# A change to a kernel

A Trainium2 kernel in raw Bass. Each change is traced through the code before it is run; then its result is given, and at the end why.

## The inputs

From the reference program:

~~~python
kernel_name = 'mk_macaron_d2_jaxref_r8_ed6a13'
~~~

The reference program's inputs, by name, type and shape:

~~~text
L0_attn_x: float32 [4, 256, 256]
L0_attn_Wq: float32 [2048, 256]
L0_attn_Wk: float32 [512, 256]
L0_attn_Wv: float32 [512, 256]
L0_attn_Wo: float32 [256, 2048]
L0_ffn_w_gate_up: float32 [2048, 256]
L0_ffn_w_down: float32 [256, 1024]
L1_attn_W_qkv: float32 [768, 256]
L1_attn_W_o: float32 [256, 256]
L1_ffn_gate_w: float32 [8, 256]
L1_ffn_w_gate: float32 [8, 256, 176]
L1_ffn_w_up: float32 [8, 256, 176]
L1_ffn_w_down: float32 [8, 176, 256]
L1_ffn_sw_gate: float32 [256, 704]
L1_ffn_sw_up: float32 [256, 704]
L1_ffn_sw_down: float32 [704, 256]
L1_ffn_shared_gate_w: float32 [256, 1]
~~~

## The kernel

This version passes the check below. Parts that the changes do not touch are left out, as marked.

~~~python
import math
from contextlib import ExitStack
import concourse.bass as bass
from concourse import mybir
P = 128
D = 256
KD = D // P
NB = 4
S = 256
TOK = NB * S
TT = TOK // P
HALF = TOK // 2
TPH = HALF // P
UPH = 2
INTER = 1024
JF = INTER // P
E, I_EXP, I_SH = 8, 176, 704
# ... lines 18 to 33 left out
NS0 = 2 * H0
RU = KV0 + H0
H1, DH1 = 16, 16
# ... lines 37 to 46 left out
SP = 2.0 ** 10
A_N, B_N, C_N, D_N = GLU + D, 4 * D, GLU, D
F32, F16, BF16, I32 = mybir.dt.float32, mybir.dt.float16, mybir.dt.bfloat16, mybir.dt.int32
# ... lines 50 to 60 left out
def macaron(nc, x_in, wa_in, wb_in, wc_in, wd_in, wg_in, rope0_in, rope1_in, mask_in, idf_in,
            tri_in, sel_in, out):
    ds = bass.ds
    ctx = ExitStack()
    with ctx:
        def sb(name, shape, dt):
            return ctx.enter_context(nc.sbuf_tensor(name, shape, dt))
        def sem(name):
            return ctx.enter_context(nc.semaphore(name))
        WA = sb("WA", [P, A_N * (JF + 1)], F32)
        WB = sb("WB", [P, B_N * (JF + 1)], F32)
# ... lines 72 to 85 left out
        XN = sb("XN", [P, NB, 2, ROW], F32)
# ... lines 87 to 91 left out
        T2 = sb("T2", [P, 2, HALF], F32)
        T3 = sb("T3", [P, HALF], F32)
        NK0 = 2 * KV0 * HALF
        KVR = sb("KVR", [P, NK0 + 2 * TT * KV0 * P], F16)
# ... lines 96 to 104 stand in the diff
        QT0 = ARENA[:, 2560:3584].bitcast(F16).rearrange("p (a s n) -> p a s n", a=2, s=2)
        HH = ARENA[:, 0:1024].bitcast(F16).rearrange("p (a s n) -> p a s n", a=2, s=2)
        PR1 = ARENA[:, 0:1152].rearrange("p (a n) -> p a n", a=3)
        PT1 = ARENA[:, 1152:3456].bitcast(F16).rearrange("p (a s n) -> p a s n", a=6, s=2)
        ROUT = sb("ROUT", [P, 1536], F32)
        RC = ROUT[:, 0:512].rearrange("p (a t e f) -> p a t e f", a=2, t=TPH, e=E)
        RL = ROUT[:, 512:576].rearrange("p (t n) -> p t n", t=TPH)
        RE = ROUT[:, 576:832].rearrange("p (a t n) -> p a t n", a=4, t=TPH)
# ... lines 113 to 134 left out
        K128 = sb("K128", [P, E], F32)
        K1024 = sb("K1024", [P, E], F32)
        ST = sb("ST", [P, 2, 4, 2], F32)
# ... lines 138 to 145 stand in the diff
        XTB = WA[:, 5900:6412].bitcast(F16).rearrange("p (a s k t) -> p a s k t", a=2, s=2, k=KD)
        HTB = WA[0:KH, 6412:6924].bitcast(F16).rearrange("p (a s k t) -> p a s k t", a=2, s=2, k=2)
        YG = [w[:, 6928:8976].rearrange("p (u t k n) -> p u t k n", u=UPH, t=2, k=2) for w in (WA, WB)]
# ... lines 149 to 163 left out
        PS = ctx.enter_context(nc.psum_tensor("PS", [P, 8, 512], F32))
# ... lines 165 to 175 left out
        w_scaled, w_lo_pool = sem("w_scaled"), sem("w_lo_pool")
        w_hi, w_lo, wg_hi, wg_lo = (sem(n) for n in ("w_hi", "w_lo", "wg_hi", "wg_lo"))
        x_sum, bn_half, bn_done = sem("x_sum"), sem("bn_half"), sem("bn_done")
        var_scaled, rstd_done, xn_done = sem("var_scaled"), sem("rstd_done"), sem("xn_done")
        turned, turned_hi, turned_lo = sem("turned"), sem("turned_hi"), sem("turned_lo")
        gate_done, up_done = sem("gate_done"), sem("up_done")
        tanh_done, gated, up_mul = sem("tanh_done"), sem("gated"), sem("up_mul")
        hid_hi, hid_lo, down_done = sem("hid_hi"), sem("hid_lo"), sem("down_done")
# ... lines 184 to 189 left out
        gathered = [sem(f"gathered{i}") for i in range(NB)]
        xb_in = [sem(f"xb_in{i}") for i in range(3)]
        yb_out = [sem(f"yb_out{i}") for i in range(3)]
# ... lines 193 to 197 left out
        v_in, v_hi, v_lo = sem("v_in"), sem("v_hi"), sem("v_lo")
        scores, max_done, shift_done = sem("scores"), sem("max_done"), sem("shift_done")
# ... lines 200 to 206 stand in the diff
        scores1, shift1_done, shifted1 = (sem(n) for n in ("scores1", "shift1_done", "shifted1"))
        exp1_done, pt1_hi, pt1_lo = (sem(n) for n in ("exp1_done", "pt1_hi", "pt1_lo"))
        pv1_done, recip1_done, o1_done, proj1_done = (sem(n) for n in ("pv1_done", "recip1_done", "o1_done", "proj1_done"))
        block = ctx.enter_context(nc.Block())
        def after(eng, semaphore, count):
            if not isinstance(count, int) or count > 0:
                eng.wait_ge(semaphore, count)
# ... lines 214 to 221 left out
        def turn_count(n, u):
            return UPH * TURNS.index((n, u // UPH)) + u % UPH
        def norm_count(n, u):
            return UPH * NORMS.index((n, u // UPH)) + u % UPH
        def steps_before(f, hf):
            return STEPS[f] + hf * TILES[f]
        def y_ready(eng, phase, u):
            hf = u // UPH
            if phase in GLU_OF:
                f = GLU_OF.index(phase)
                eng.wait_ge(down_done, steps_before(f, hf) + TILES[f])
            elif phase == 1:
                eng.wait_ge(proj_done, NS0 * hf + NS0 - 1 + u % UPH)
# ... lines 235 to 238 left out
        def rows(f, j):
            return slice(0, P // 2 if last_tile(f, j) else P)
        def weights(f):
# ... lines 242 to 248 stand in the diff
            return SIDE if (n, hf) == (6, 0) else 2 * hf
        def y_tiles(u, phase=None):
# ... lines 251 to 270 left out
        ORDER = [("a", j) for j in range(JF)] + [("b", j) for j in range(JF)]
# ... lines 272 to 276 left out
        READY_C, W_ALL = ORDER.index(("d", 0)), len(ORDER)
# ... lines 278 to 285 left out
        def wait_split(eng, count):
            eng.wait_ge(w_lo, count)
            eng.wait_ge(w_lo_pool, count)
# ... lines 289 to 308 left out
        def run_glu(eng, f, hf, step, side, parts=(0, 99)):
# ... lines 310 to 326 left out
        def slot_total(i, m):
            return len([g for g in range(NBK * (m + 1)) if g % 3 == i])
# ... lines 329 to 344 left out
        def qkv_bank(t):
            return SIDE if t >= TPH else 4 + t % 2
        def v_bank(t):
            return SIDE + 1 if t >= TPH else t % 2
# ... lines 349 to 356 stand in the diff
            r = rows(f, j)
            return T3[r, :] if low_on_pool(f, hf, j) else PS[r, up_bank(f, a), :]
# ... lines 359 to 361 left out
        def _(sp):
# ... lines 363 to 365 left out
            sp.dma_start(WA[:, A_N:2 * A_N], wa_in[:, 0:A_N]).then_inc(dma_a[0], 16)
            sp.dma_start(WA[:, 2 * A_N:3 * A_N], wa_in[:, A_N:2 * A_N]).then_inc(dma_a[1], 16)
            sp.dma_start(X[:, TPH:, :], x3[:, TPH:, :]).then_inc(dma_x[1], 16)
            sp.dma_start(WA[:, 3 * A_N:4 * A_N], wa_in[:, 2 * A_N:3 * A_N]).then_inc(dma_a[2], 16)
            sp.dma_start(WA[:, 4 * A_N:5 * A_N], wa_in[:, 3 * A_N:4 * A_N]).then_inc(dma_a[3], 16)
            sp.dma_start(WA[:, 5 * A_N:], wa_in[:, 4 * A_N:]).then_inc(dma_a[4], 16)
            for dst, src in ((ROPE0, rope0_in), (ROPE1, rope1_in), (TRI, tri_in)):
                sp.dma_start(dst.ap(), src).then_inc(dma_const, 16)
            sp.dma_start(WB[:, B_N:], wb_in).then_inc(dma_b[0], 16)
# ... lines 375 to 381 left out
            for table in XS:
                t3 = table.rearrange("(a p) d -> p a d", p=P)
                sp.dma_start(t3[:, :, 0:D + 1], ROUT[:, 0:D + 1].rearrange("p (o n) -> p o n", o=1)
                             .broadcast_to([P, ROWS // P, D + 1])).then_inc(dma_z, 16)
                sp.dma_start(t3[:, :, D + 1:ROW], FREE[:, :].rearrange("p (a o) -> p a o", o=1),
                             allow_slow_non_contiguous=True).then_inc(dma_z, 16)
            sp.wait_ge(proj_done, 2 * NS0)
# ... lines 389 to 415 left out
        def _(pool):
            pl = nc.gpsimd
# ... lines 418 to 423 left out
            def turn(n, hf, units=range(UPH)):
                for u in (UPH * hf + i for i in units):
                    c = norm_count(n, u)
                    pool.wait_ge(bn_done, 2 * c + 2)
                    pl.tensor_scalar(RSTD[:, u, 0, :], MV[:, u, :, 1], SX ** -2, EPS * SX ** -2,
                                     ALU.mult, ALU.add).then_inc(var_scaled, 1)
                    pool.wait_ge(var_scaled, c + 1)
                    pl.tensor_tensor(RSTD[:, u, 1, :], RSTD[:, u, 0, :], NHALF[:, :],
                                     ALU.pow).then_inc(rstd_done, 1)
            def split(c, raw, hi, lo, back):
# ... lines 434 to 438 left out
                pl.tensor_tensor(r, r, by.broadcast_to(list(r.shape)), ALU.mult).then_inc(w_scaled, 1)
                pool.wait_ge(w_scaled, c + 1)
                pl.tensor_tensor(share(lo, 1), r, share(hi, 1), ALU.subtract).then_inc(w_lo_pool, 1)
            def glu_step(f, hf, j, a):
# ... lines 443 to 445 left out
                if low_on_pool(f, hf, j):
                    pool.wait_ge(hid_hi, st + 1)
                    r = rows(f, j)
                    pl.tensor_tensor(HH[r, a, 1, :], T3[r, :], HH[r, a, 0, :], ALU.subtract).then_inc(hid_lo, 1)
# ... lines 450 to 458 left out
            def scatter(n, hf, tiles=range(TPH)):
                m = ROUTED.index((n, hf)) // 2
                pool.wait_ge(dma_z, 64)
                pool.wait_ge(idx_done, ROUTED.index((n, hf)) + 1)
# ... lines 463 to 467 left out
            def results(m, b):
                g = NBK * m + b
                pool.wait_ge(ye_copied, g + 1)
# ... lines 471 to 476 stand in the diff
                pl.memset(VB1[:, 0, :, :, DH1:], 1.0).then_inc(ones_set, 1)
                pool.wait_ge(ones_set, 1)
                pl.memset(VB1[:, 1, :, :, DH1:], 0.0).then_inc(ones_set, 1)
                pool.wait_ge(ones_set, 2)
            def rope_sine(r, a):
                pool.wait_ge(rope_swap, 2 * r + 2)
                t2 = T2[:, a, :].rearrange("p (b t) -> p b t", b=2)
                pl.tensor_tensor(t2, t2, ROPE0[:, 1:2, :].broadcast_to([P, 2, S]), ALU.mult).then_inc(rope_sin, 1)
            def rope_add(r, a):
                pool.wait_ge(rope_cos, r + 1)
                pool.wait_ge(rope_sin, r + 1)
                pl.tensor_tensor(T1[:, a, :], T1[:, a, :], T2[:, a, :], ALU.add).then_inc(rope_sum, 1)
            def step0(hf, p, x):
# ... lines 490 to 498 left out
                pl.tensor_tensor(pr, pr, rs.broadcast_to([P, 2, S]), ALU.mult).then_inc(norm_done, 1)
# ... lines 500 to 514 left out
            def rotated1(t):
                a = t % 2
                pool.wait_ge(rope1_mul, 3 * t + 3)
                pl.tensor_tensor(T1[:, a, :], T1[:, a, :], T2[:, a, :], ALU.add).then_inc(rope1_sum, 1)
            def q1_low(t):
                a = t % 2
                pool.wait_ge(qk1_hi, 2 * t + 1)
                t4 = T1[:, a, :].rearrange("p (h o n) -> p h o n", o=1, n=DH1)
                q4 = QK1[:, a, 0:H1, :].rearrange("p h (c s n) -> p h c s n", c=2, s=2)
                pl.tensor_tensor(q4[:, :, :, 1, :], t4[:, 0:H1].broadcast_to([P, H1, 2, DH1]),
                                 q4[:, :, :, 0, :], ALU.subtract).then_inc(qk1_lo, 1)
            def k1_low(t):
                a = t % 2
                pool.wait_ge(qk1_hi, 2 * t + 2)
                t4 = T1[:, a, :].rearrange("p (h o n) -> p h o n", o=1, n=DH1)
                k4 = QK1[:, a, H1:, :].rearrange("p h (s c n) -> p h s c n", c=2, s=2)
                pl.tensor_tensor(k4[:, :, 1, :, :], t4[:, H1:].broadcast_to([P, H1, 2, DH1]),
                                 k4[:, :, 0, :, :], ALU.subtract).then_inc(qk1_lo, 1)
            def attention1():
                rotated1(0)
                rotated1(1)
                q1_low(0)
                k1_low(0)
# ... lines 538 to 559 stand in the diff
                        q1_low(TPH + Q_AT.index(w - 5))
                    if w - 6 in Q_AT:
                        k1_low(TPH + Q_AT.index(w - 6))
                    if w == OUT_AT + 6:
# ... lines 564 to 567 left out
            pl.memset(ROUT[:, 0:D + 1], 0.0).then_inc(rows_zero, 1)
            pl.iota(IOT[:, :], [[1, 32]], base=0, channel_multiplier=0).then_inc(iota_done, 1)
            pl.iota(IDP[:, :], [[2 * P, ROWS // P + TT]], base=0, channel_multiplier=2).then_inc(iota_done, 1)
# ... lines 571 to 579 left out
            for i in range(NBK + 2):
                if 2 <= i < 18 and i % 2 == 0:
# ... lines 582 to 589 stand in the diff
            for b in range(NBK):
                results(1, b)
        @block.scalar
        def _(act):
            sc = nc.scalar
# ... lines 595 to 597 left out
            def split(c, raw, hi, lo, back):
                after(act, w_lo, c - back + 1)
                after(act, w_lo_pool, c - back + 1)
                sc.activation(hi, raw, ACT.Copy, scale=SW).then_inc(w_hi, 1)
            def turn_high(n, hf):
                for u in range(UPH * hf, UPH * hf + UPH):
                    act.wait_ge(turned, turn_count(n, u) + 1)
                    sc.activation(XT[:, 0, :, u * S:(u + 1) * S],
                                  PS[:, turn_bank(n, u), :].rearrange("p (k t) -> p k t", k=KD),
                                  ACT.Copy).then_inc(turned_hi, 1)
            def routing(n, hf):
                m = ROUTED.index((n, hf))
                act.wait_ge(route_diff, m + 1)
                sc.activation(RE[:, 1, :, 0:E], RE[:, 0, :, 0:E], ACT.Exp).then_inc(route_act, 1)
                sc.activation(RE[:, 1, :, E:GATES], RL[:, :, E:GATES], ACT.Tanh, scale=0.5).then_inc(route_act, 1)
# ... lines 613 to 615 left out
            def glu_gate(f, hf, j, a):
# ... lines 617 to 628 left out
                sc.activation(T1[r, 0, :], PS[r, GATE[a], :], ACT.Tanh, scale=0.5 / (SX * SW)).then_inc(tanh_done, 1)
                if last_tile(f, j):
                    sc.activation(T1[r, 1, :], PS[P // 2:, GATE[a], :], ACT.Copy).then_inc(up_done, 1)
# ... lines 632 to 653 left out
            def step0(hf, p, x):
                st, r = NS0 * hf + 4 * p + x, RU * hf + KV0 + 2 * p
                more, before = not (isinstance(p, int) and p >= P0 - 1), not (isinstance(p, int) and p in (0, P0))
                if lagged(p, x, 2, P0):
                    act.wait_ge(pt_done, st - 1)
                    after(act, pv_done, st - 3)
                    bank = odd_bank(hf) + 1 if x % 2 else 6
                    sc.activation(PT0[:, x % 2, 0, :], PS[:, bank, :], ACT.Copy, scale=SP).then_inc(pt_hi, 1)
                if lagged(p, x, 0, P0):
                    act.wait_ge(shift_done, st + 1)
                    bank = odd_bank(hf) if x % 2 else 5
# ... lines 665 to 713 left out
            def values1_high(t):
                act.wait_ge(v1_in, t + 1)
                sc.activation(VB1[:, 0, t, :, 0:DH1], PS[:, v_bank(t), 0:D].rearrange("p (h n) -> p h n", n=DH1),
                              ACT.Copy, scale=SQ / (SX * SW)).then_inc(v1_hi, 1)
            def qk1_high(t):
                a = t % 2
                act.wait_ge(rope1_sum, t + 1)
                after(act, k1_turned, t - 1)
                t4 = T1[:, a, :].rearrange("p (h o n) -> p h o n", o=1, n=DH1)
                q4 = QK1[:, a, 0:H1, :].rearrange("p h (c s n) -> p h c s n", c=2, s=2)
                k4 = QK1[:, a, H1:, :].rearrange("p h (s c n) -> p h s c n", c=2, s=2)
                sc.activation(q4[:, :, :, 0, :], t4[:, 0:H1].broadcast_to([P, H1, 2, DH1]),
                              ACT.Copy).then_inc(qk1_hi, 1)
                sc.activation(k4[:, :, 0, :, :], t4[:, H1:].broadcast_to([P, H1, 2, DH1]),
                              ACT.Copy).then_inc(qk1_hi, 1)
# ... lines 729 to 739 stand in the diff
                    act.wait_ge(xb_turned, g + 1)
                    after(act, gu_done, g - 1)
                    sc.activation(XTB[:, g % 2, 0], PS[:, TXB, 0:2 * P].rearrange("p (k t) -> p k t", k=KD),
                                  ACT.Copy).then_inc(xtb_hi, 1)
# ... lines 744 to 755 left out
                def hidden_high(b):
# ... lines 757 to 759 left out
                    sc.activation(HTB[:, g % 2, 0], PS[0:KH, THB, 0:2 * P].rearrange("p (k t) -> p k t", k=2),
                                  ACT.Copy).then_inc(htb_hi, 1)
# ... lines 762 to 774 left out
            def attention1():
# ... lines 776 to 778 left out
                qk1_high(1)
                values1_high(2)
                values1_high(3)
                for t in range(2):
# ... lines 783 to 794 stand in the diff
                    after(act, pv1_done, w - 5)
                    sc.activation(PT1[:, w % 6, 0, :], PS[:, bank, 0:384], ACT.Exp, bias=LNSP[:, :],
                                  scale=SC1 / SQ ** 2).then_inc(pt1_hi, 1)
                    after(act, pt1_lo, w - 2)
                    sc.activation(PR1[:, w % 3, :], PS[:, bank, 0:384], ACT.Exp, bias=LNSP[:, :],
                                  scale=SC1 / SQ ** 2).then_inc(exp1_done, 1)
                    if w in V_AT:
                        values1_high(TPH + V_AT.index(w))
                    if w - 4 in Q_AT:
# ... lines 804 to 814 stand in the diff
            sc.activation(LNSP2[:, :], LNSP[:, :], ACT.Tanh).then_inc(table, 1)
            act.wait_ge(dma_a[0], 16)
            split(*split_a(0))
            turn_high(0, 0)
            act.wait_ge(dma_wg, 16)
            sc.activation(WGS[:, 0, :, :], WGR[:, :, :], ACT.Copy, scale=SW).then_inc(wg_hi, 1)
# ... lines 821 to 846 left out
        def _(dve):
# ... lines 848 to 865 left out
            def combine(m, u):
# ... lines 867 to 873 left out
                ins.then_inc(x_sum, 1)
            def add_phase(phase, u):
# ... lines 876 to 879 left out
                v.scalar_tensor_tensor(X[:, 2 * u:2 * u + 2, :], y_tiles(u, phase), Y_SCALE[phase],
                                       X[:, 2 * u:2 * u + 2, :], ALU.mult, ALU.add).then_inc(x_sum, 1)
            def turn_add(n, u):
                if n:
                    add_phase(n - 1 if n < 5 else 4, u)
            def turn_variance(n, u):
                c, phase = norm_count(n, u), n - 1 if n < 5 else 4
                if n:
                    dve.wait_ge(x_sum, phase * NB + u + 1)
                else:
                    dve.wait_ge(dma_x[u // UPH], 16)
                for t in range(2):
                    v.bn_stats(BST[:, u, t, :], X[:, 2 * u + t, :]).then_inc(bn_half, 1)
                dve.wait_ge(bn_half, 2 * c + 2)
                for t in range(2):
                    v.bn_aggr(MV[:, u, t, :], BST[:, u, t, :]).then_inc(bn_done, 1)
            def turn_stats(n, hf, units=range(UPH)):
                for u in (UPH * hf + i for i in units):
                    turn_add(n, u)
                    turn_variance(n, u)
            def turn_norm(n, hf, units=range(UPH)):
                if n == 4:
                    dve.wait_ge(scattered[hf], 16 * 2 * TPH)
                for u in (UPH * hf + i for i in units):
                    dve.wait_ge(rstd_done, norm_count(n, u) + 1)
                    for t in range(2):
                        v.tensor_scalar(XN[:, u, t, 0:D], X[:, 2 * u + t, :], MV[:, u, t, 0:1],
                                        RSTD[:, u, 1, t:t + 1], ALU.subtract, ALU.mult).then_inc(xn_done, 1)
            def turn_low(n, hf):
                for u in range(UPH * hf, UPH * hf + UPH):
                    dve.wait_ge(turned_hi, turn_count(n, u) + 1)
                    v.tensor_tensor(XT[:, 1, :, u * S:(u + 1) * S],
                                    PS[:, turn_bank(n, u), :].rearrange("p (k t) -> p k t", k=KD),
                                    XT[:, 0, :, u * S:(u + 1) * S], ALU.subtract).then_inc(turned_lo, 1)
# ... lines 914 to 916 left out
                ins.then_inc(route, 1)
                dve.wait_ge(route, made[0])
# ... lines 919 to 925 stand in the diff
                dve.wait_ge(logits, at)
                link(v.tensor_scalar(RL[:, :, 0:GATES], PS[:, route_bank(n, hf), 0:TPH * 16].rearrange("p (t n) -> p t n", t=TPH)
                                     [:, :, 0:GATES], 1 / (SX * SW), None, ALU.mult))
# ... lines 929 to 941 stand in the diff
                                     KB[:, 0:2].rearrange("p (k o q) -> p k o q", o=1, q=1)
                                     .broadcast_to([P, 2, TPH, E]), ALU.is_equal))
            def routing_slots(n, hf):
                at = ROUTED.index((n, hf)) + 1
# ... lines 946 to 979 left out
            def routing_weights(n, hf):
                dve.wait_ge(route_act, 2 * ROUTED.index((n, hf)) + 2)
# ... lines 982 to 1099 left out
            def step0(hf, p, x):
                st, r = NS0 * hf + 4 * p + x, RU * hf + KV0 + 2 * p
                more, before = not (isinstance(p, int) and p >= P0 - 1), not (isinstance(p, int) and p in (0, P0))
                if lagged(p, x, 0, P0):
                    dve.wait_ge(scores, st + 1)
                    bank = odd_bank(hf) if x % 2 else 5
# ... lines 1106 to 1118 left out
                if lagged(p, x, 2, P0):
                    dve.wait_ge(pt_hi, st - 1)
                    bank = odd_bank(hf) + 1 if x % 2 else 6
# ... lines 1122 to 1171 left out
            def rotate1(t):
                a = t % 2
                dve.wait_ge(qk1_in, t + 1)
                after(dve, qk1_lo, 2 * t - 2)
                ps = PS[:, qkv_bank(t), :]
                p2, t2 = (x.rearrange("p (h n e) -> p h n e", n=DH1 // 2, e=2) for x in (ps, T2[:, a, :]))
                sn = ROPE1[:, t % 2:t % 2 + 1, 1, :].rearrange("p o (n e) -> p o n e", e=2)
                v.tensor_tensor(T1[:, a, :].rearrange("p (h n) -> p h n", n=DH1), ps.rearrange("p (h n) -> p h n", n=DH1),
                                ROPE1[:, t % 2:t % 2 + 1, 0, :].broadcast_to([P, 2 * H1, DH1]),
                                ALU.mult).then_inc(rope1_mul, 1)
                for e in range(2):
                    v.tensor_tensor(t2[:, :, :, e], p2[:, :, :, 1 - e],
                                    sn[:, :, :, e].broadcast_to([P, 2 * H1, DH1 // 2]),
                                    ALU.mult).then_inc(rope1_mul, 1)
            def values1_low(t):
                dve.wait_ge(v1_hi, t + 1)
                v.scalar_tensor_tensor(VB1[:, 1, t, :, 0:DH1],
                                       PS[:, v_bank(t), 0:D].rearrange("p (h n) -> p h n", n=DH1),
                                       SQ / (SX * SW), VB1[:, 0, t, :, 0:DH1], ALU.mult,
# ... lines 1191 to 1198 stand in the diff
                for qt, cols in ((0, slice(0, P)), (1, slice(P, 3 * P))):
                    v.tensor_reduce(MB1[:, g % 2, 2 * qt + i:2 * qt + i + 1], PS[:, i, cols], AX.X, ALU.max,
                                    negate=True).then_inc(shift1_done, 1)
            def normalise(n):
# ... lines 1203 to 1208 left out
                v.tensor_tensor(O1S[:, TPH * hf:TPH * hf + 4, ds(g * DH1, DH1)], o[:, :, 0:DH1],
                                r1.broadcast_to([P, 4, DH1]), ALU.mult).then_inc(o1_done, 1)
            def attention1():
                rotate1(0)
                rotate1(1)
# ... lines 1214 to 1228 stand in the diff
                    if w + 2 < 2 * UN:
                        maxima(w + 2)
                    if w >= 5 and w % 2:
                        normalise((w - 5) // 2)
                    if w - 1 in Q_AT:
# ... lines 1234 to 1254 stand in the diff
                turn_low(5, 1)
            dve.wait_ge(dma_id, 16)
# ... lines 1257 to 1304 left out
        def _(pe):
            te = nc.tensor
# ... lines 1307 to 1311 left out
            def turn(n, hf):
                for u in range(UPH * hf, UPH * hf + UPH):
                    if n == 5:
                        pe.wait_ge(o1_done, NG1 * (hf + 1))
                    else:
                        pe.wait_ge(xn_done, 2 * norm_count(n, u) + 2)
                    for t in range(2):
                        for k in range(KD):
                            src = O1S[:, 2 * u + t, k * P:(k + 1) * P] if n == 5 else XN[:, u, t, k * P:(k + 1) * P]
                            ins = te.transpose(PS[:, turn_bank(n, u), k * S + t * P:k * S + (t + 1) * P], src, IDF[:, :])
                    ins.then_inc(turned, 1)
# ... lines 1323 to 1466 left out
            def step0(hf, p, x):
                st, r = NS0 * hf + 4 * p + x, RU * hf + KV0 + 2 * p
                a = x % 2
                if lagged(p, x, 0, P0):
# ... lines 1471 to 1474 left out
                    bank = odd_bank(hf) if a else 5
# ... lines 1476 to 1483 left out
                if lagged(p, x, 2, P0):
                    pe.wait_ge(norm_done, st - 1)
                    after(pe, pt_lo, st - 3)
                    bank = odd_bank(hf) + 1 if a else 6
# ... lines 1488 to 1510 left out
            def attention0(hf, n, th):
# ... lines 1512 to 1520 left out
                pe.wait_ge(turned_lo, turn_count(1, UPH * hf + 1) + 1)
# ... lines 1522 to 1543 left out
                for x in range(4):
                    if x == 1:
                        pe.wait_ge(turned_lo, turn_count(n, UPH * th + 1) + 1)
# ... lines 1547 to 1554 left out
            def queries_keys1(t):
                for k in range(KD):
                    ins = product(PS[:, qkv_bank(t), :].rearrange("p (c n) -> p c n", c=2),
                                  lambda s: XT[:, s, k, ds(t * P, P)], lambda s: WD16[:, 3 * k:3 * k + 2, s, :],
                                  k == 0, k == KD - 1)
                ins.then_inc(qk1_in, 1)
            def values1(t):
                for k in range(KD):
                    ins = product(PS[:, v_bank(t), 0:D], lambda s: XT[:, s, k, ds(t * P, P)],
                                  lambda s: WD16[:, 3 * k + 2, s, :], k == 0, k == KD - 1)
                ins.then_inc(v1_in, 1)
            def turn_q(t):
                pe.wait_ge(qk1_lo, 2 * t + 1)
                for x in range(H1 // 2):
                    src = QK1[:, t % 2, :, :].rearrange("p h n -> p (h n)")[:, x * P:(x + 1) * P]
                    ins = te.transpose(PS[:, q_bank(t), :].bitcast(F16)[:, x * P:(x + 1) * P], src, IDH[:, :])
                ins.then_inc(q1_turned, 1)
            def turn_k(t):
                pe.wait_ge(qk1_lo, 2 * t + 2)
                for x in range(H1 // 2):
                    y = x + H1 // 2
                    src = QK1[:, t % 2, :, :].rearrange("p h n -> p (h n)")[:, y * P:(y + 1) * P]
                    ins = te.transpose(PS[:, K_BANK, :].bitcast(F16)[:, x * P:(x + 1) * P], src, IDH[:, :])
                ins.then_inc(k1_turned, 1)
            def diagonal(bank):
                return PS[:, bank, 0:BLK1 * P].rearrange("p (b n) -> p b n", b=BLK1)[:, 0:BLK1:2, :]
            def twice(x):
# ... lines 1582 to 1603 stand in the diff
                hf, g, i = unit(w)
                bank = keys_bank(w)
# ... lines 1606 to 1612 left out
            def values_of(w):
# ... lines 1614 to 1616 left out
                for qt in range(2):
                    for kt in range(qt + 1):
                        blk = qt + kt
                        c0 = (2 * i + qt) * 32
# ... lines 1621 to 1623 left out
            def output(u):
                pe.wait_ge(turned_lo, turn_count(5, UPH * (u // UPH) + 1) + 1)
# ... lines 1626 to 1631 left out
            def attention1():
                pe.wait_ge(ones_set, 2)
                wait_split(pe, W_ALL)
                pe.wait_ge(turned_lo, turn_count(4, 1) + 1)
# ... lines 1636 to 1639 left out
                for t in range(2):
                    pe.wait_ge(rope1_mul, 3 * t + 3)
                    queries_keys1(2 + t)
# ... lines 1643 to 1661 stand in the diff
                    turned_scores(w)
# ... lines 1663 to 1685 stand in the diff
                        pe.wait_ge(q1_copied, t + 1)
                        turn_k(t)
                    if w == OUT_AT:
# ... lines 1689 to 1699 stand in the diff
                pe.wait_ge(idx_done, 3)
                turn(5, 1)
# ... lines 1702 to 1804 left out
~~~

## The check

Each version is built for the chip and then run in the instruction-level simulator with its race detector on. The run must end, and the outputs must be finite and agree with the reference within bounds. A version can fail by a data race, a semaphore race, a deadlock, NaN or inf, wrong values, a read of memory that it has not written, or a refusal by the build. The simulator fills memory that was never written with NaN and refuses most reads of bytes that still belong to an earlier tile.

## Change 1, to the kernel above

~~~diff
--- before.py
+++ after.py
@@ -96,9 +96,9 @@
         KT0 = KVR[:, 0:NK0].rearrange("p (s g t) -> p s g t", s=2, g=KV0)
         V0 = KVR[:, NK0:].rearrange("p (s t n) -> p s t n", s=2, t=TT)
         PAIRS = H1 // 2 * HALF
-        KT1 = [KVR[:, n * PAIRS:(n + 1) * PAIRS].rearrange("p (h t) -> p h t", t=HALF) for n in range(2)]
+        KZ1A = KVR[:, 0:2 * PAIRS].rearrange("p (h t) -> p h t", t=HALF)
         QT1A = KVR[:, 2 * PAIRS:3 * PAIRS].rearrange("p (h t) -> p h t", t=HALF)
-        ARENA = sb("ARENA", [P, 3584], F32)
+        ARENA = sb("ARENA", [P, 4736], F32)
         PR0 = ARENA[:, 0:1024].rearrange("p (a n) -> p a n", a=2)
         PT0 = ARENA[:, 1024:2048].bitcast(F16).rearrange("p (a s n) -> p a s n", a=2, s=2)
         OT0 = ARENA[:, 2048:2560].bitcast(F16).rearrange("p (a s n) -> p a s n", a=2, s=2)
@@ -138,8 +138,10 @@
         MB1 = sb("MB1", [P, 2, 4], BF16)
         R1 = sb("R1", [P, 2, 4], F32)
         VB1 = WA[:, 0:TT * H1 * VC1].bitcast(F16).rearrange("p (s t h n) -> p s t h n", s=2, t=TT, h=H1)
-        QT1 = [QT1A, WA[:, 4352:6400].bitcast(F16).rearrange("p (h t) -> p h t", t=HALF)]
-        QK1 = WA[:, 6400:8448].bitcast(F16).rearrange("p (a h n) -> p a h n", a=2, h=2 * H1)
+        KZ1 = [KZ1A, WA[:, 4352:8448].bitcast(F16).rearrange("p (h t) -> p h t", t=HALF)]
+        QT1B = [WA[:, 8448:9216].bitcast(F16).rearrange("p (h t) -> p h t", t=HALF),
+                ARENA[:, 3456:4736].bitcast(F16).rearrange("p (h t) -> p h t", t=HALF)]
+        QK1 = WB[:, 6912:8960].bitcast(F16).rearrange("p (a h n) -> p a h n", a=2, h=2 * H1)
         O1S = WA[:, 2304:2304 + TT * D].rearrange("p (t n) -> p t n", t=TT)
         XB = WA[:, 4352:4352 + 3 * ROW].rearrange("p (i n) -> p i n", i=3)
         YB = WA[:, 5132:5900].rearrange("p (i n) -> p i n", i=3)
@@ -200,7 +202,7 @@
         exp_done, recip_done, norm_done = sem("exp_done"), sem("recip_done"), sem("norm_done")
         pt_done, pt_hi, pt_lo = sem("pt_done"), sem("pt_hi"), sem("pt_lo")
         pv_done, ot_hi, ot_lo, proj_done = sem("pv_done"), sem("ot_hi"), sem("ot_lo"), sem("proj_done")
-        ones_set = sem("ones_set")
+        kz_zero, ones_set = sem("kz_zero"), sem("ones_set")
         qk1_in, v1_in, v1_hi, v1_lo = sem("qk1_in"), sem("v1_in"), sem("v1_hi"), sem("v1_lo")
         rope1_mul, rope1_sum, qk1_hi, qk1_lo = (sem(n) for n in ("rope1_mul", "rope1_sum", "qk1_hi", "qk1_lo"))
         q1_turned, k1_turned, q1_copied, k1_copied = (sem(n) for n in ("q1_turned", "k1_turned", "q1_copied", "k1_copied"))
@@ -242,7 +244,7 @@
             return WA16 if f < 2 else WC16
         SIDE = 6
         def turn_bank(n, u):
-            return SIDE + u % UPH if n == 5 or (n == 6 and u < UPH) else u
+            return SIDE + u % UPH if n == 5 or (n == 6 and u < UPH) or (n == 4 and u >= UPH) else u
         def output_bank(u):
             return SIDE + u if u < UPH else u
         def route_bank(n, hf):
@@ -349,8 +351,14 @@
         def q_bank(t):
             return SIDE + 1 if t >= TPH else SIDE
         K_BANK = SIDE + 1
-        Q_AT, V_AT, TQ_AT, TK_AT = (None, 4, 11, 17), (None, 9, 16, 22), (5, 12, 18, 24), (7, 14, 20, 26)
+        Q_AT, V_AT, TQ_AT, TK_AT = (3, 9, 15, 20), (5, 14, 20, 25), (10, 16, 22, 27), (12, 18, 24, 29)
         OUT_AT = UN + 5
+        def queries_of(hf, pair):
+            if hf == 0:
+                return QT1A[:, pair, :]
+            return QT1B[0][:, pair, :] if pair < 3 else QT1B[1][:, pair - 3, :]
+        def even_odd(hf):
+            return KZ1[hf].rearrange("p (h e) t -> p h e t", e=2)
         def up_bank(f, a):
             return UP + a
         def hidden_tile(f, hf, j, a):
@@ -471,6 +479,14 @@
                 pool.wait_ge(dix_done, g + 1)
                 pl.indirect_dma_start(YT, bass.IndirectOffsetOnAxis(ap=DIX[:, b:b + 1], axis=0), YB[:, g % 3, :], None,
                                       bounds_check=2 * ROWS + 2 * TOK - 1).then_inc(yb_out[g % 3], 16)
+            def zeros1(hf, heads):
+                pool.wait_ge(proj_done, 2 * NS0)
+                for e in range(2):
+                    rows = slice(P // 2, P) if e == 0 else slice(0, P // 2)
+                    pl.memset(even_odd(hf)[rows, heads, e, :], 0.0).then_inc(kz_zero, 1)
+                    zeros[0] += 1
+                    pool.wait_ge(kz_zero, zeros[0])
+            zeros = [0]
             def ones1():
                 pool.wait_ge(proj_done, 2 * NS0)
                 pool.wait_ge(down_done, STEPS[2])
@@ -538,22 +554,17 @@
                 q1_low(1)
                 k1_low(1)
                 rotated1(2)
+                rotated1(3)
                 turn(4, 1, (0,))
-                rotated1(3)
                 q1_low(2)
                 k1_low(2)
                 turn(4, 1, (1,))
                 q1_low(3)
                 k1_low(3)
-                rotated1(TPH)
                 for w in range(2 * UN):
                     pool.wait_ge(exp1_done, w + 1)
                     pl.tensor_tensor(PT1[:, w % 6, 1, :], PR1[:, w % 3, :], PT1[:, w % 6, 0, :],
                                      ALU.subtract).then_inc(pt1_lo, 1)
-                    if w == 2:
-                        q1_low(TPH)
-                    if w == 3:
-                        k1_low(TPH)
                     if w - 3 in Q_AT:
                         rotated1(TPH + Q_AT.index(w - 3))
                     if w - 5 in Q_AT:
@@ -582,8 +593,19 @@
                     split(*split_d(i // 2 - 1))
                 if i >= 2:
                     results(0, i - 2)
+                if i in (5, 9, 13, 17):
+                    n = (i - 5) // 4
+                    pool.wait_ge(w_lo_pool, READY_C + 2 * n + 2)
+                    pool.wait_ge(hid_lo, steps_before(2, 1))
+                    zeros1(0, slice(2 * n, 2 * n + 2))
+            for i in range(3):
+                pool.wait_ge(yb_out[i], 16 * slot_total(i, 0))
+            zeros1(1, slice(0, 5))
             ones1()
             turn(4, 0)
+            pool.wait_ge(x_sum, 3 * NB + UPH)
+            pool.wait_ge(rstd_done, norm_count(4, 1) + 1)
+            zeros1(1, slice(5, 8))
             attention1()
             run_glu(pool, 3, 0, glu_step, glu_side)
             scatter(6, 1)
@@ -729,11 +751,17 @@
             def queries1(t):
                 act.wait_ge(q1_turned, t + 1)
                 q = PS[:, q_bank(t), :].bitcast(F16).rearrange("p (h t) -> p h t", t=P)
-                sc.activation(QT1[t // TPH][:, :, ds(t % TPH * P, P)], q, ACT.Copy).then_inc(q1_copied, 1)
+                cols = ds(t % TPH * P, P)
+                if t < TPH:
+                    sc.activation(QT1A[:, :, cols], q, ACT.Copy).then_inc(q1_copied, 1)
+                    return
+                sc.activation(QT1B[0][:, :, cols], q[:, 0:3, :], ACT.Copy)
+                sc.activation(QT1B[1][:, :, cols], q[:, 3:, :], ACT.Copy).then_inc(q1_copied, 1)
             def keys1(t):
-                act.wait_ge(k1_turned, t + 1)
-                k = PS[:, K_BANK, :].bitcast(F16).rearrange("p (h t) -> p h t", t=P)
-                sc.activation(KT1[t // TPH][:, :, ds(t % TPH * P, P)], k, ACT.Copy).then_inc(k1_copied, 1)
+                act.wait_ge(k1_copied, 2 * t + 1)
+                k = PS[P // 2:, K_BANK, :].bitcast(F16).rearrange("p (h t) -> p h t", t=P)
+                sc.activation(even_odd(t // TPH)[P // 2:, :, 1, ds(t % TPH * P, P)], k,
+                              ACT.Copy).then_inc(k1_copied, 1)
             def expert_blocks(m):
                 def tokens_high(b):
                     g = NBK * m + b
@@ -783,12 +811,9 @@
                     queries1(t)
                     keys1(t)
                     qk1_high(2 + t)
-                turn_high(4, 1)
                 for t in range(2, TPH):
                     queries1(t)
                     keys1(t)
-                values1_high(TPH)
-                qk1_high(TPH)
                 for w in range(2 * UN):
                     bank = keys_bank(w)
                     act.wait_ge(shifted1, w + 1)
@@ -804,11 +829,15 @@
                         qk1_high(TPH + Q_AT.index(w - 4))
                     if w in TQ_AT:
                         queries1(TPH + TQ_AT.index(w))
+                    if w in TK_AT:
+                        keys1(TPH + TK_AT.index(w))
+                    if w == 1:
+                        turn_high(4, 1)
                     if w == OUT_AT + 1:
                         turn_high(5, 0)
-                    if w == OUT_AT + 10:
+                    if w == OUT_AT + 11:
                         turn_high(6, 0)
-                    if w == OUT_AT + 14:
+                    if w == OUT_AT + 16:
                         routing(6, 0)
                 turn_high(5, 1)
             act.wait_ge(zeroed, 5)
@@ -919,7 +948,12 @@
             def per_expert(x):
                 return x.broadcast_to([P, TPH, E])
             def routing_ranks(n, hf):
-                l, m, rank = RL[:, :, 0:E], RE[:, 2, :, 0:1], RE[:, 3, :, 0:E]
+                routing_maxima(n, hf)
+                routing_ties(n, hf)
+                routing_above(n, hf)
+                routing_selected(n, hf)
+            def routing_maxima(n, hf):
+                l, m = RL[:, :, 0:E], RE[:, 2, :, 0:1]
                 at = ROUTED.index((n, hf)) + 1
                 if at == 1:
                     dve.wait_ge(dma_z, 64)
@@ -929,13 +963,21 @@
                 v.tensor_reduce(m, l, AX.X, ALU.max).then_inc(max_route, 1)
                 dve.wait_ge(max_route, at)
                 v.tensor_tensor(RE[:, 0, :, 0:E], l, per_expert(m), ALU.subtract).then_inc(route_diff, 1)
-                lf = l.rearrange("p t (o e) -> p t o e", o=1).broadcast_to([P, TPH, E, E])
-                le = l.rearrange("p t (e o) -> p t e o", o=1).broadcast_to([P, TPH, E, E])
+            def each_pair():
+                l = RL[:, :, 0:E]
+                return (l.rearrange("p t (o e) -> p t o e", o=1).broadcast_to([P, TPH, E, E]),
+                        l.rearrange("p t (e o) -> p t e o", o=1).broadcast_to([P, TPH, E, E]))
+            def routing_ties(n, hf):
+                lf, le = each_pair()
                 link(v.tensor_tensor(RC[:, 0], lf, le, ALU.is_equal))
                 link(v.tensor_tensor(RC[:, 0], RC[:, 0], TRI[:, :, :].rearrange("p (o e) f -> p o e f", o=1)
                                      .broadcast_to([P, TPH, E, E]), ALU.mult))
+            def routing_above(n, hf):
+                lf, le = each_pair()
                 link(v.tensor_tensor(RC[:, 1], lf, le, ALU.is_gt))
                 link(v.tensor_tensor(RC[:, 0], RC[:, 0], RC[:, 1], ALU.add))
+            def routing_selected(n, hf):
+                rank = RE[:, 3, :, 0:E]
                 link(v.tensor_reduce(rank, RC[:, 0], AX.X, ALU.add))
                 v.tensor_scalar(MSK[:, TPH * hf:TPH * hf + TPH, :], rank, 2.0, None, ALU.is_lt).then_inc(sel_done, 1)
                 link(v.tensor_tensor(EQ, rank.rearrange("p (o t) e -> p o t e", o=1).broadcast_to([P, 2, TPH, E]),
@@ -1191,8 +1233,8 @@
                                        ALU.subtract).then_inc(v1_lo, 1)
             def keys1(t):
                 dve.wait_ge(k1_turned, t + 1)
-                k = PS[:, K_BANK, :].bitcast(F16).rearrange("p (h t) -> p h t", t=P)
-                v.tensor_copy(KT1[t // TPH][:, :, ds(t % TPH * P, P)], k).then_inc(k1_copied, 1)
+                k = PS[0:P // 2, K_BANK, :].bitcast(F16).rearrange("p (h t) -> p h t", t=P)
+                v.tensor_copy(even_odd(t // TPH)[0:P // 2, :, 0, ds(t % TPH * P, P)], k).then_inc(k1_copied, 1)
             def maxima(w):
                 hf, g, i = unit(w)
                 dve.wait_ge(scores1, w + 1)
@@ -1214,15 +1256,18 @@
                 values1_low(0)
                 values1_low(1)
                 turn_stats(4, 1, (0,))
+                dve.wait_ge(kz_zero, 12)
                 rotate1(2)
                 values1_low(2)
-                turn_stats(4, 1, (1,))
+                keys1(0)
                 rotate1(3)
                 values1_low(3)
-                turn_norm(4, 1)
-                turn_low(4, 1)
-                rotate1(TPH)
-                values1_low(TPH)
+                keys1(1)
+                turn_stats(4, 1, (1,))
+                turn_norm(4, 1, (0,))
+                keys1(2)
+                turn_norm(4, 1, (1,))
+                keys1(3)
                 maxima(0)
                 maxima(1)
                 for w in range(2 * UN):
@@ -1234,21 +1279,35 @@
                         rotate1(TPH + Q_AT.index(w - 1))
                     if w - 1 in V_AT:
                         values1_low(TPH + V_AT.index(w - 1))
-                    if w - 1 in TK_AT:
-                        keys1(TPH + TK_AT.index(w - 1))
+                    if w in TK_AT:
+                        keys1(TPH + TK_AT.index(w))
+                    if w == 1:
+                        turn_low(4, 1)
                     if w == OUT_AT + 1:
                         turn_low(5, 0)
+                    if w == OUT_AT + 4:
+                        turn_stats(6, 0, (0,))
                     if w == OUT_AT + 5:
-                        turn_stats(6, 0)
+                        turn_add(6, 1)
+                    if w == OUT_AT + 6:
+                        turn_variance(6, 1)
                     if w == OUT_AT + 7:
-                        turn_norm(6, 0)
-                    if w == OUT_AT + 10:
+                        turn_norm(6, 0, (0,))
+                    if w == OUT_AT + 8:
+                        turn_norm(6, 0, (1,))
+                    if w == OUT_AT + 11:
                         turn_low(6, 0)
-                    if w == OUT_AT + 13:
-                        routing_ranks(6, 0)
-                    if w == OUT_AT + 18:
+                    if w == OUT_AT + 14:
+                        routing_maxima(6, 0)
+                    if w == OUT_AT + 15:
+                        routing_ties(6, 0)
+                    if w == OUT_AT + 16:
+                        routing_above(6, 0)
+                    if w == OUT_AT + 17:
+                        routing_selected(6, 0)
+                    if w == OUT_AT + 20:
                         routing_slots(6, 0)
-                    if w == OUT_AT + 20:
+                    if w == OUT_AT + 22:
                         routing_weights(6, 0)
                 normalise(2 * NG1 - 2)
                 normalise(2 * NG1 - 1)
@@ -1582,22 +1641,20 @@
                 return x.rearrange("p (o n) -> p o n", o=1).broadcast_to([P, 2, P])
             def scores_of(w):
                 hf, g, i = unit(w)
-                r = slice(g % 2 * P // 2, (g % 2 + 1) * P // 2)
                 after(pe, shift1_done, 2 * (w - 2) + 2)
                 for qt, c0 in ((0, 0), (1, P)):
-                    te.matmul(PS[:, i, c0:c0 + (qt + 1) * P], QT1[hf][r, g // 2, i * S + qt * P:i * S + (qt + 1) * P],
-                              KT1[hf][r, g // 2, i * S:i * S + (qt + 1) * P], start=qt == 0, stop=False,
+                    te.matmul(PS[:, i, c0:c0 + (qt + 1) * P], queries_of(hf, g // 2)[:, i * S + qt * P:i * S + (qt + 1) * P],
+                              KZ1[hf][:, g, i * S:i * S + (qt + 1) * P], start=qt == 0, stop=False,
                               skip_group_check=True)
                 te.matmul(diagonal(i), IDB[:, :], twice(MASK[:, :]), start=False, stop=True,
                           skip_group_check=True).then_inc(scores1, 1)
             def turned_scores(w):
                 hf, g, i = unit(w)
-                r = slice(g % 2 * P // 2, (g % 2 + 1) * P // 2)
                 bank = keys_bank(w)
                 after(pe, exp1_done, w - 1)
                 for kt in range(2):
-                    te.matmul(PS[:, bank, 2 * kt * P:2 * P + kt * P], KT1[hf][r, g // 2, i * S + kt * P:i * S + (kt + 1) * P],
-                              QT1[hf][r, g // 2, i * S + kt * P:(i + 1) * S], start=kt == 0, stop=False,
+                    te.matmul(PS[:, bank, 2 * kt * P:2 * P + kt * P], KZ1[hf][:, g, i * S + kt * P:i * S + (kt + 1) * P],
+                              queries_of(hf, g // 2)[:, i * S + kt * P:(i + 1) * S], start=kt == 0, stop=False,
                               skip_group_check=True)
                 te.matmul(diagonal(bank), MASK[:, :], twice(IDB[:, :]), start=False, stop=False, skip_group_check=True)
             def shift(w):
@@ -1643,19 +1700,14 @@
                     pe.wait_ge(v1_lo, t + 1)
                     values1(2 + t)
                 for t in range(TPH):
-                    if t == TPH - 1:
-                        turn(4, 1)
                     after(pe, q1_copied, t)
                     turn_q(t)
-                    after(pe, k1_copied, t)
+                    after(pe, k1_copied, 2 * t)
                     turn_k(t)
-                pe.wait_ge(turned_lo, turn_count(4, 3) + 1)
-                pe.wait_ge(q1_copied, TPH)
-                queries_keys1(TPH)
-                pe.wait_ge(k1_copied, TPH)
-                values1(TPH)
                 pe.wait_ge(v1_lo, TPH)
                 pe.wait_ge(rope1_mul, 3 * TPH)
+                pe.wait_ge(q1_copied, TPH)
+                pe.wait_ge(k1_copied, 2 * TPH)
                 scores_of(0)
                 scores_of(1)
                 for w in range(2 * UN):
@@ -1663,23 +1715,26 @@
                     shift(w)
                     if w == UN - 2:
                         pe.wait_ge(q1_copied, TT)
-                        pe.wait_ge(k1_copied, TT)
+                        pe.wait_ge(k1_copied, 2 * TT)
                     if w + 2 < 2 * UN:
                         scores_of(w + 2)
                     if w >= 3:
                         values_of(w - 3)
+                    if w == 0:
+                        turn(4, 1)
                     if w in Q_AT:
                         t = TPH + Q_AT.index(w)
+                        pe.wait_ge(turned_lo, turn_count(4, 3) + 1)
                         pe.wait_ge(rope1_mul, 3 * t)
                         queries_keys1(t)
                     if w in V_AT:
                         t = TPH + V_AT.index(w)
-                        pe.wait_ge(k1_copied, t)
+                        pe.wait_ge(k1_copied, 2 * t)
                         values1(t)
                     if w in TQ_AT:
                         t = TPH + TQ_AT.index(w)
                         pe.wait_ge(v1_lo, t + 1)
-                        pe.wait_ge(k1_copied, t)
+                        pe.wait_ge(k1_copied, 2 * t)
                         turn_q(t)
                     if w in TK_AT:
                         t = TPH + TK_AT.index(w)
@@ -1689,11 +1744,11 @@
                         turn(5, 0)
                     if w in (OUT_AT + 3, OUT_AT + 4):
                         output(w - OUT_AT - 3)
-                    if w == OUT_AT + 9:
+                    if w == OUT_AT + 10:
                         turn(6, 0)
-                    if w == OUT_AT + 12:
+                    if w == OUT_AT + 13:
                         route_logits(6, 0)
-                    if w == OUT_AT + 16:
+                    if w == OUT_AT + 19:
                         prefix(6, 0)
                 for w in range(2 * UN - 3, 2 * UN):
                     values_of(w)
~~~

### Trace

1. Hunks in order.
- KVR: `KT1` becomes `KZ1A` (two PAIRS); `ARENA` grows from 3584 to 4736 words.
- WA/WB: `KZ1[1]` = WA 4352:8448, `QT1B` = WA 8448:9216 plus ARENA 3456:4736, and `QK1` moves from WA 6400:8448 to WB 6912:8960.
- Semaphore `kz_zero`; `turn_bank` for n=4, u>=2 becomes 6, 7; new `Q_AT`, `V_AT`, `TQ_AT`, `TK_AT`, `queries_of`, `even_odd`.
- Pool: `zeros1` (memsets), attention1 reordered, `zeros1` calls before attention1.
- ACT: `queries1` is split in two, `keys1` copies partitions 64:128; `turn_high(4, 1)` moves to w==1.
- DVE: the routing functions are split, `keys1` copies partitions 0:64, wait `kz_zero` 12, norms and turns moved.
- PE: full 128-partition score matmuls, `k1_copied` counts doubled, `turn(4, 1)` at w==0.

2. Shapes. PAIRS = 16//2 * 512 = 4096 f16. `KZ1A` holds 8192 f16 = 16 heads of 512, and `QT1A` is 8192:12288, unchanged. `KZ1[1]`: 4096 words = 8192 f16 = 16 heads, 256 words each. `QT1B[0]`: 768 words = 3 pairs; `QT1B[1]`: 1280 words = 5 pairs; the sum is 8. `PT1` ends at ARENA word 3456, where `QT1B[1]` begins. `QK1`: 2*32*64 f16 = 2048 words. All fit. ARENA grows by 4608 bytes per partition; the full total cannot be formed from the printed lines.

3. Do the zeros cover the halves nobody copies? Even heads get data in partitions 0:64 and zero in 64:128; odd heads the opposite. `zeros1` uses `slice(P // 2, P) if e == 0`, matching. Calls: i = 5, 9, 13, 17 give pairs 0:2, 2:4, 4:6, 6:8; then 0:5 and 5:8 for hf=1. Increments: 8 + 2 + 2 = 12, equal to DVE's `dve.wait_ge(kz_zero, 12)`. The product with the full-row query pair gives the single head's score. This closes.

4. `k1_copied` now has two producers. For t: DVE waits `k1_turned` t+1 and increments to 2t+1; ACT waits 2t+1 and increments to 2t+2; PE waits 2t before `turn_k(t)`. For t=0: 1, 2. For t=3: 7, 8 and PE waits 8. For t=7 the value is 16 = 2*TT. Each increment is chained behind the previous one, so no wait is met by a different producer. In the V_AT wait, t=4 asks for 8, already reached. Closed.

5. `queries1` for t>=4: the first activation carries no increment. The Trainium skill's PSUM page states the ScalarE queue is strict FIFO, and the second activation carries `q1_copied`. Its ordering over the first rests on same-engine completion; both write disjoint buffers. Nothing printed shows a later engine seeing the first one unfinished. The point is weak but leads to no definite fault.

6. Could turn(4,1) at w==0 deadlock? PE waits `xn_done` from `turn_norm(4, 1, (0,))` and `(1,)`, which DVE issues before `maxima(0)`. Those need `rstd_done` from pool's `turn(4, 1, ...)`, issued before pool's w loop. ACT w==1 `turn_high` waits `turned`; DVE w==1 `turn_low` waits `turned_hi`; PE needs `turned_lo` only at w==3. DVE's wait for 12 zeros needs pool past `x_sum` 3*4+2 = 14; units 0 and 1 of the phase are combined for turn(4,0), which precedes this. No cycle is visible. Banks 6 and 7 are free by `q1_copied` 4 and `k1_copied` 8.

7. Who else owns the WA range of `KZ1[1]`? XB, YB, XTB and HTB lie in 4352:6924. Pairs 0:5 cover 4352:6912, after all `yb_out` totals. Pairs 5:8 cover 6912:8448 and overlap `YG[0]` at 6928:8976. Their guard is `pool.wait_ge(x_sum, 3 * NB + UPH)`: units 0 and 1 have been combined. That closes WA only if `YG[0]` serves those two units.

8. Now the WB range of `QK1`. `YG = [w[:, 6928:8976]... for w in (WA, WB)]` also places `YG[1]` at WB 6928:8976, while `QK1` is WB 6912:8960. Is `YG[1]` live when `QK1` is written? The body of `combine` is left out, so the mapping must come from elsewhere. In the passing version `QK1` was WA 6400:8448: a=0 at 6400:7424 and a=1 at 7424:8448. These overlap WA slot 0 (6928:7952) and slot 1 (7952:8976). ACT filled both copies behind only `rope1_sum` and `k1_turned`, and no wait put the units 2 and 3 combines before them: DVE's `turn_stats(4, 1, (0,))` and `(1,)` follow `rotate1(0)` and `rotate1(1)`. A version passing the race detector therefore cannot have had units 2 and 3 gathered into WA. With two buffers of UPH units, they use WB. The guard in step 7 agrees: WA is released once `x_sum` counts units 0 and 1.

9. Follow unit 2. DVE in attention1: `rotate1(0)`, `rotate1(1)`, `values1_low(0)`, `values1_low(1)`, then `turn_stats(4, 1, (0,))`. That calls `turn_add(4, 2)`, then `add_phase(3, 2)`, whose combine reads `YG[1]` unit slot 0, WB 6928:7952. Meanwhile pool runs `rotated1(0)`, raising `rope1_sum` to 1. ACT's `qk1_high(0)` has `act.wait_ge(rope1_sum, t + 1)` and `after(act, k1_turned, t - 1)`, the latter empty for t=0. It writes the high halves in `QK1` a=0, WB 6912:7936. Pool's `q1_low(0)` and `k1_low(0)` write the low halves there behind `qk1_hi`. The overlap with unit 2 is 6928:7936.

10. Does any wait put the combine first? The chain into `qk1_high(0)` is `queries_keys1`, `rotate1(0)`, `rotated1(0)`. On DVE, `rotate1(0)` comes before the combine, so it proves nothing about it. Pool's last `x_sum` wait is 14, units 0 and 1 only. The `kz_zero` 12 wait is on DVE and after `turn_stats(4, 1, (0,))`. ACT and pool are free to write while DVE has not read. Unit 3 at 7952:8976 meets `QK1` a=1, 7936:8960, and its combine is now even later, after `keys1(1)`. DVE reaches it only after `keys1(0)` has waited `k1_turned` 1, so `QK1` a=0 is already fully in use; `keys1(1)` waits `k1_turned` 2, which requires `qk1_lo` 4, so `QK1` a=1 was written before unit 3 is combined. The gathered data there is overwritten for certain.

11. The gather DMA into `YG[1]` itself is left out; its `gathered` completion was needed by the combine, which follows these writes, so no printed edge orders it before `QK1` either. This gives a write against write as well as a write against read.

12. Remaining routing hunks: maxima, ties, above and selected run in the old order with w 14 to 17 after OUT_AT. ACT `routing(6, 0)` at +16 follows `route_diff` at +14, and weights at +22 follow. `prefix` at +19 precedes slots at +20. No fault.

13. Weighing: the wrong values of step 10 follow from the same overlap, but the unordered accesses of ACT/pool writes and DVE combine reads in WB 6928:8960 are met first by the race detector. The mapping of `YG[1]` is inferred from the passing version, which leaves some doubt. The forecast is a data race on WB between the new `QK1` and the gathered rows of units 2 and 3.

Verdict before the run: it fails with a data race (chance of passing: 12 in 100).

### Result

The version failed with a data race.

~~~text
RaceCondition: Single-core race (core 0)
WRITE(WB) without proper synchronization with prior op WRITE(WB) that updates gathered2 to 16, but this WRITE only waited on gathered2 >= 0. The prior op is SDMA packets on HWDGE queue of SP (qSPDynamicHW) engines 0,1,2,3,4,5,6,7,8,9,10,11,12,13,14,15 (#86 on engine 0).
Prior Instruction I-532 :  SP DMACopy out=[dt.float32@WB_set+6928:[[9216, 128], [512, 2], [1, 512]]] in=[dt.float32@yt_rows_set+4980736:[[512, 128], [65536, 2], [1, 512]]] queue=qSPDynamicHW mode=Copy oob_is_err=True cce_op=AluOpType.bypass single_packet=False ant_dge_precooked=True  update:S[gathered2]+=16
Current Instruction I-3295 : ACT Activation wait:S[rope1_sum]>=1 out=[dt.float16@WB_set+13824:[[18432, 128], [32, 32], [1, 16]]] in=[dt.float32@T1_set:[[1024, 128], [16, 16], [0, 2], [1, 16]], 0, 1, 0] func=ActivationFunctionType.Copy  update:S[qk1_hi]++1
~~~

## Trying a fix

Steps 8 to 10 found this fault. `QK1` at WB 6912:8960 lies on unit 2's gather I-532 (WB+6928, `gathered2` to 16). I-3295 is `qk1_high(0)`, a float16 write at WB+13824, word 6912, behind only `rope1_sum>=1`. It needs an edge from both combines.

~~~diff
--- before.py
+++ after.py
@@ -741,4 +741,5 @@
                 a = t % 2
                 act.wait_ge(rope1_sum, t + 1)
+                act.wait_ge(x_sum, 4 * NB)
                 after(act, k1_turned, t - 1)
                 t4 = T1[:, a, :].rearrange("p (h o n) -> p h o n", o=1, n=DH1)
@@ -1254,7 +1255,7 @@
                 rotate1(0)
                 rotate1(1)
+                turn_stats(4, 1)
                 values1_low(0)
                 values1_low(1)
-                turn_stats(4, 1, (0,))
                 dve.wait_ge(kz_zero, 12)
                 rotate1(2)
@@ -1264,5 +1265,4 @@
                 values1_low(3)
                 keys1(1)
-                turn_stats(4, 1, (1,))
                 turn_norm(4, 1, (0,))
                 keys1(2)
~~~

`x_sum` reaches 16 only after units 2 and 3 are combined, each likely behind its gather. ACT then writes `QK1`, and Pool follows through `qk1_hi`. Both combines now precede `values1_low(0)`, so DVE needs nothing from the waiting ACT. The risks are a left-out dependence of `combine` on later work and another tenant of WB 6912:8960 or ARENA that the race hid; the waits make a cycle unlikely. Chance of passing: 77 in 100.

The patched version passed the check.

The run confirms the missing order, not a chip's behaviour (not run there). The patch cures the fault. For tile 0, "It needs an edge from both combines" is false: `QK1` a=0 ends at word 7936, before unit 3, so `3 * NB + 3` would do there. "DVE needs nothing from the waiting ACT" rested on the left-out `combine`. So did the wait on the gathers: no printed line shows `combine` waiting for `gathered`, though the pass bears it out. The patch gives up overlap of combines and first splits, and unit 3's later `turn_stats`; no hunk was tested alone.

## Why change 1 failed

The deciding rule is in the message, and the Trainium skill's DMA page agrees: only the full completion count says that the data has landed. Before the change `QK1` lay over `YG[0]`. PE waited `turned_lo` for units 0 and 1 of norm 4 before the first products, so their combines preceded every write to `QK1`.

A chip can be harmed: for unit 3, DVE combines only after `keys1(1)`, by which time `QK1` a=1 is written. If the gather landed earlier, the combine reads q/k bits; if it lands later, it can overwrite `QK1` before the transposes (not run).

The trace in hindsight. The forecast was right. Steps 8 to 11 decided it, with step 11 naming the write against write.

Step 13 is false: "ACT/pool writes and DVE combine reads" are "met first". The reported pair is SP's gather write and ACT's write.

Step 10 is false in "overwritten for certain": with no edge, as step 11 itself says, the gather may land after ACT's write. Step 11's "the combine, which follows these writes" holds for unit 3; no printed line puts unit 2's combine after the writes to `QK1` a=0, and its order with `qk1_high(0)` rests on left-out lines of ACT's `attention1`.

Step 8's mapping was inferred from the passing version, with the `combine` body left out. The message settles it for unit 2. Step 11 also rested on the left-out gather lines. No second fault was named; the two activations of step 5 stand in the patched version, which passed.

To carry over. When a scratch view moves to another range of a shared buffer, list every other view of that range, DMA destinations included. Then, for each piece where a live view overlaps, find the order that puts its last earlier write and read before the first new write to that piece.
